# A change to a kernel

A Trainium2 kernel in raw Bass. Each change is traced through the code before it is run; then its result is given, and at the end why.

## The inputs

The reference program's inputs, by name, type and shape:

~~~text
x: float32 [1, 256, 256, 128]
L0_conv_single_mask: bool [1, 256]
L0_conv_ln_gamma: float32 [128]
L0_conv_ln_beta: float32 [128]
L0_conv_Wq: float32 [128, 128]
L0_conv_Wk: float32 [128, 128]
L0_conv_Wv: float32 [128, 128]
L0_conv_Wb: float32 [128, 4]
L0_conv_Wg: float32 [128, 128]
L0_conv_Wout: float32 [128, 128]
L1_conv_A_kernel: float32 [128, 7, 7]
L1_conv_B_kernel: float32 [128, 7, 7]
L1_conv_gate_A_kernel: float32 [128, 7, 7]
L1_conv_gate_B_kernel: float32 [128, 7, 7]
L1_conv_W_out: float32 [128, 128]
L1_conv_b_out: float32 [128]
~~~

## The kernel

This version passes the check below. Parts that the changes do not touch are left out, as marked.

~~~python
from contextlib import ExitStack
import concourse.bass as bass
from concourse import mybir
F32 = mybir.dt.float32
F16 = mybir.dt.float16
U8 = mybir.dt.uint8
U32 = mybir.dt.uint32
ALU = mybir.AluOpType
ACT = mybir.ActivationFunctionType
AX = mybir.AxisListType
ds = bass.ds
P = 128
C = 128
N = 256
HEADS, DH = 4, 32
G, GC = 32, 4
TAPS = 7
# ... lines 18 to 20 left out
WT = N // P
BH, BW = 8, 16
assert BH * BW == P
HB, WB = N // BH, N // BW
PITCH = BW + 2 * R
WROWS = BH + 2 * R
WIN = WROWS * PITCH
TAPROWS = TAPS * 2 * PITCH
# ... lines 29 to 34 stand in the diff
SROWS = 8
STRIPS = HB // SROWS
HPAD = N + 2 * BH
class Chain:
    def __init__(self, eng, sem, base=0):
        self.eng, self.sem, self.base, self.n = eng, sem, base, 0
    def link(self, ins):
        self.n += 1
        ins.then_inc(self.sem, 1)
    def wait(self):
        self.eng.wait_ge(self.sem, self.base + self.n)
    def step(self, ins):
        self.link(ins)
        self.wait()
def hold(eng, sem, value, passed):
    eng.wait_ge(sem, value)
    eng.sem_inc(passed, 1)
def bcast_rows(t, n):
    return t.unsqueeze(1).to_broadcast([t.shape[0], n, t.shape[1]])
def pair(t, step):
    return bass.AP(t.tensor, t.offset, [list(x) for x in t.ap[:-1]] + [[step, 2], list(t.ap[-1])])
def setup_stage(nc, d, b):
    with ExitStack() as ctx:
        def sem(name):
            return ctx.enter_context(nc.semaphore(name))
        def sb(name, shape, dt=F32):
            return ctx.enter_context(nc.sbuf_tensor(name, shape, dt))
# ... lines 62 to 72 stand in the diff
        block = ctx.enter_context(nc.Block())
        @block.sync
        def _(sp):
            for k, name in enumerate(("gB", "kB")):
                sp.dma_start(raw[:, k, :], d[name]).then_inc(raw_in, 16)
            for name in ("wq", "wk", "wv", "wg", "wo", "w2", "wb"):
                sp.dma_start(b[name][:, :], d[name]).then_inc(w_in, 16)
            sp.dma_start(b["gamma"][:, :], d["gamma"]).then_inc(w_in, 16)
            sp.dma_start(b["beta"][:, :], d["beta"]).then_inc(w_in, 16)
            sp.dma_start(b["bout"][:, :], d["bout"].partition_broadcast(P)).then_inc(w_in, 16)
            sp.dma_start(b["mask8"][:, :], d["mask"].partition_broadcast(P)).then_inc(w_in, 16)
            sp.wait_ge(w_in, 16 * 11)
            sp.wait_ge(peak_ready, 1)
            sp.dma_start(d["peaks"], peak[:, :]).then_inc(peaks_in, 16)
            sp.wait_ge(peaks_in, 16)
            sp.dma_start(peaks[:, :, :].rearrange("p c k -> p (c k)"),
                         d["peaks"].rearrange("c k -> (c k)").partition_broadcast(P)).then_inc(peaks_in, 16)
            sp.wait_ge(flat_ready, 5)
            sp.dma_start(d["flat"], flat[:, :, :]).then_inc(flat_out, 16)
            sp.wait_ge(flat_out, 16)
        @block.vector
        def _(dve):
            ch = Chain(dve, chain)
# ... lines 96 to 108 stand in the diff
            dve.wait_ge(flat_ready, 1)
            high, low = (flat[:, h, 0:TAPROWS].rearrange("p (t k u) -> p t k u", k=2, u=PITCH)[:, :, :, PITCH - TAPS:PITCH]
                         for h in range(2))
            for k in range(2):
                taps = scaled[:, k, :].rearrange("p (t u) -> p t u", u=TAPS)
                dve.tensor_copy(high[:, :, k, :], taps).then_inc(flat_ready, 1)
                dve.wait_ge(flat_ready, 2 + 2 * k)
                dve.tensor_tensor(low[:, :, k, :], taps, high[:, :, k, :],
                                  ALU.subtract).then_inc(flat_ready, 1)
        @block.gpsimd
        def _(pool):
            ch = Chain(pool, pool_chain)
            ch.link(pool.memset(b["ident"][:, :], 0.0))
# ... lines 122 to 127 left out
def stats_stage(nc, d, b):
# ... lines 129 to 132 left out
    with ExitStack() as ctx:
        def sem(name):
            return ctx.enter_context(nc.semaphore(name))
        def sb(name, shape):
            return ctx.enter_context(nc.sbuf_tensor(name, shape, F32))
# ... lines 138 to 145 left out
        used, chain, sp_passed = sem("st_used"), sem("st_chain"), sem("st_spp")
# ... lines 147 to 158 left out
        def _(dve):
# ... lines 160 to 173 left out
            dve.tensor_tensor(me[:, 1, :], me[:, 1, :], mv[:, :, 1], ALU.add).then_inc(me_ready, 1)
# ... lines 175 to 178 left out
            dve.tensor_scalar(rs[:, 2, :], rs[:, 1, :], GN_EPS, None, ALU.add).then_inc(var_ready, 1)
# ... lines 180 to 194 left out
def norm_stage(nc, d, b):
# ... lines 196 to 199 left out
    with ExitStack() as ctx:
        def sem(name):
            return ctx.enter_context(nc.semaphore(name))
        def sb(name, shape):
            return ctx.enter_context(nc.sbuf_tensor(name, shape, F32))
# ... lines 205 to 218 left out
        scaled, centred, mv_ready, rstd_ready, normed = (sem(f"no_{x}") for x in
                                                         ("scaled", "centred", "mv", "rstd", "normed"))
        z_psum, z_ready, b_psum, b_read = (sem(f"no_{x}") for x in ("zpsum", "zready", "bpsum", "bread"))
        pool_own, dve_own = sem("no_pool"), sem("no_dve")
        tr_ready, neg_ready = sem("no_tr"), sem("no_neg")
        tr_read = sem("no_trread")
        sp_passed, dve_passed, pool_passed = sem("no_spp"), sem("no_dvep"), sem("no_poolp")
# ... lines 226 to 268 left out
        def _(sp):
            for s in range(2):
                sp.dma_start(xt[s][:, :, :], xv[:, s * T:(s + 1) * T, :]).then_inc(loaded[s], 16)
            with sp.Fori(0, NQ // 2 - 1) as n:
                for s in range(2):
                    hold(sp, scaled, n * 2 + s + 1, sp_passed)
                    sp.dma_start(xt[s][:, :, :], xv[:, ds(n * (2 * T) + (2 + s) * T, T), :]).then_inc(loaded[s], 16)
        @block.gpsimd
        def _(pool):
            def scale(n, s, half, first):
# ... lines 279 to 281 left out
                pool.tensor_tensor(xn[s][:, :, :], xt[s][:, :, :], bcast_rows(b["gn_a"][:, :], T), ALU.mult)\
                    .then_inc(scaled, 1)
# ... lines 284 to 292 left out
        def _(dve):
# ... lines 294 to 304 left out
            dve.tensor_scalar(negm[:, :], b["mask8"][:, :], NEG, -NEG, ALU.mult, ALU.add).then_inc(neg_ready, 1)
            dve.wait_ge(b_read, NQ)
            for k in range(WT):
                for h in range(HEADS):
                    dve.tensor_copy(bias_q[:, k, h, :].rearrange("p (t m b) -> p t m b", t=WT, b=WB),
                                    bias_t[:, k, h, :].rearrange("p (b t m) -> p t m b", t=WT, b=WB)).then_inc(neg_ready, 1)
            dve.wait_ge(neg_ready, 1)
            for h in range(HEADS):
                dve.wait_ge(tr_ready, h + 1)
# ... lines 314 to 319 stand in the diff
            pe_transpose(pe, 1, 1)
            pe_bias(pe, 0, 0)
            pe_bias(pe, 1, 1)
# ... lines 323 to 328 left out
            pe.wait_ge(neg_ready, 1 + WT * HEADS)
            for h in range(HEADS):
                if h >= 2:
                    pe.wait_ge(tr_read, h - 1)
# ... lines 333 to 338 left out
        def _(act):
            def copy_out(n, s, m):
                for k in range(2):
                    act.wait_ge(z_psum, n * 2 + k + 1)
                    act.activation(zt[s][:, k * 512:(k + 1) * 512], zp[2 * s + k][:, :], ACT.Identity,
                                   bias=b["beta"][:, :], scale=b["gamma"][:, :]).then_inc(z_ready, 1)
                act.wait_ge(z_ready, n * 2 + 2)
                act.dma_start(d["znt"][:, ds(n * (T * P), T * P)], zt[s][:, :]).then_inc(stored[s], 16)
# ... lines 347 to 355 left out
def attention_stage(nc, d, b):
    xv = [d["x"][0].rearrange("r (b t m) c -> t r m b c", t=WT, m=BW // WT)[t] for t in range(WT)]
    nat = [d["x1"].rearrange("r (b t m) c -> t r m b c", t=WT, m=BW // WT)[t] for t in range(WT)]
# ... lines 359 to 378 stand in the diff
        rec = [sb(f"at_rec{s}", [P, WT * HEADS]) for s in range(2)]
        rb = [sb(f"at_rb{s}", [P, WT * HEADS, DH]) for s in range(2)]
        pt = [sb(f"at_pt{k}", [P, WT, N]) for k in range(2)]
        g1 = sb("at_g1", [P, N])
        og = [sb(f"at_og{s}", [P, N]) for s in range(2)]
        x1 = [sb(f"at_x1{s}", [P, WT, C]) for s in range(2)]
        dev = sb("at_dev", [P, WT, C])
# ... lines 386 to 426 stand in the diff
                for t in range(WT):
# ... lines 428 to 440 stand in the diff
            for s in range(2):
                sp.wait_ge(stored[s], N // 2 * STORES * 16)
        @block.tensor
        def _(pe):
            def project(r, u):
                s = u % 2
# ... lines 447 to 473 stand in the diff
                pe.wait_ge(p_ready, r * HEADS + (h + 1))
                if u >= 1 or h >= 2:
                    if h % 2 == 0:
# ... lines 477 to 484 left out
            def values(r, u, h):
                if h == 0:
                    pe.wait_ge(v_ready, r + 1)
                    if u >= 1:
                        pe.wait_ge(og_ready, r)
                if h % 2 == 0:
                    pe.wait_ge(pt_even, r * 2 + (h // 2 + 1))
                else:
# ... lines 493 to 499 stand in the diff
                pe.wait_ge(rb_ready, r + 1)
                for j in range(WT):
                    last = nc.tensor.transpose(or_ps[:, 1, j * P:(j + 1) * P],
                                               rb[u % 2][:, j * HEADS:(j + 1) * HEADS, :].rearrange("p h c -> p (h c)"),
                                               b["ident"][:, :])
                last.then_inc(r_done, 1)
            def output(r, u):
                pe.wait_ge(og_ready, r + 1)
                if u >= 1:
                    pe.wait_ge(x1_ready, r)
                for j in range(WT):
# ... lines 511 to 530 stand in the diff
                    values(i - 1, u - 1, HEADS - 1)
                    sums(i - 1, u - 1)
# ... lines 533 to 546 stand in the diff
                hold(dve, s_done, r * HEADS + (h + 1), dve_passed)
                for j in range(WT):
                    last = dve.tensor_tensor_reduce(out=probs[u % 2][:, h, j, :], in0=s_ps[h % 2][:, j, :],
                                                    in1=b["nbias"][:, j, h, :], scale=1.0, scalar=3.0e38,
                                                    op0=ALU.add, op1=ALU.min, accum_out=top[u % 2][:, j, h:h + 1])
                last.then_inc(s_read, 1)
            def copy_pt(r, u, h):
                dve.wait_ge(pt_done, r * HEADS + (h + 1))
                if u >= 1 or h >= 2:
                    dve.wait_ge(o_done, r * HEADS + (h - 1))
                dve.tensor_copy(pt[h % 2][:, :, :], pt_ps[h % 2][:, :, :]).then_inc(pt_odd, 1)
            def reciprocals(r, u):
                dve.wait_ge(p_ready, r * HEADS + HEADS)
                if u >= 2:
                    dve.wait_ge(rb_ready, r - 1)
                dve.reciprocal(rec[u % 2][:, :], tot[u % 2][:, :, :].rearrange("p t h -> p (t h)")).then_inc(rec_ready, 1)
# ... lines 563 to 569 stand in the diff
                if u >= 2:
                    dve.wait_ge(w_done, r - 1)
                dve.tensor_tensor(og[u % 2][:, :], g1[:, :], or_ps[:, 0, :], ALU.mult).then_inc(og_ready, 1)
            def residual(r, u):
                s = u % 2
                dve.wait_ge(w_done, r + 1)
                dve.wait_ge(x_in[s], (r + (2 - s)) * 16)
                if u >= 2:
                    dve.wait_ge(stored[s], (r - s) * (8 * STORES))
# ... lines 579 to 620 stand in the diff
                act.wait_ge(pt_done, r * HEADS + (h + 1))
# ... lines 622 to 638 stand in the diff
            def spread(r, u):
                pool.wait_ge(rec_ready, r + 1)
                if u >= 2:
# ... lines 642 to 666 stand in the diff
    SC = 1.0 / (N * N // P * GC)
    with ExitStack() as ctx:
        def sem(name):
            return ctx.enter_context(nc.semaphore(name))
        def sb(name, shape):
            return ctx.enter_context(nc.sbuf_tensor(name, shape, F32))
# ... lines 673 to 691 left out
        conv_ready, gates, b_ready, act_own, sp_ready, h_ready, t_done, ht_ready, o_done = (
# ... lines 693 to 695 left out
        def _(sp):
            sq = d["square"]
# ... lines 698 to 706 left out
            sp.dma_start(x1c[:, :], sq[R:R + TAPS, R:R + TAPS, :]).then_inc(small_in, 16)
# ... lines 708 to 715 left out
        def _(dve):
            ch = Chain(dve, chain)
            ch.step(dve.tensor_tensor(sums[:, :, :], b["acc"][:, :, 0:C], b["acc"][:, :, C:2 * C], ALU.add))
# ... lines 719 to 724 left out
            dve.tensor_scalar(rs[:, 2, :], rs[:, 1, :], GN_EPS, None, ALU.add).then_inc(var_ready, 1)
            ch.step(dve.tensor_tensor(m0[:, :], tot[:, 0, :], b["mean0"][:, :].rearrange("p (g c) -> p g c", c=GC)[:, :, 0],
                                      ALU.add))
# ... lines 728 to 734 left out
            ch.step(dve.tensor_tensor(patch[:, :, :], patch[:, :, :], bcast_rows(b["mean0"][0:K2, :], K2), ALU.subtract))
# ... lines 736 to 783 left out
def conv_stage(nc, d, b):
    TG = 8
    TGS = CCH // TG
    EG = 4
    SUB = 16
    SUBS = CCH // SUB
    EGS = SUB // EG
    XR = SROWS + 2
    XP = 2
# ... lines 793 to 795 left out
    with ExitStack() as ctx:
        def sem(name):
            return ctx.enter_context(nc.semaphore(name))
        def sb(name, shape, dt=F32):
            return ctx.enter_context(nc.sbuf_tensor(name, shape, dt))
# ... lines 801 to 811 left out
        centred, scaled, high_ready, low_ready, zeroed = (sem(f"cv_{x}") for x in ("cen", "sca", "hi", "lo", "zero"))
# ... lines 813 to 816 left out
        sp_passed, pool_passed, act_passed = sem("cv_spp"), sem("cv_poolp"), sem("cv_actp")
# ... lines 818 to 821 left out
        def _(sp):
            sp.sem_inc(low_ready, PIECES)
            def load(q, s, j):
                hold(sp, low_ready, q * (STRIPS * PIECES) + (s * PIECES + j + 1), sp_passed)
                v = d["x1h"][ds(q, 1), (s * SROWS + j * XP) * BH:(s * SROWS + (j + 1) * XP) * BH].squeeze(0)
                v = v.rearrange("(a h) m b c -> h m a (b c)", h=BH).rearrange("h m a x -> (h m) a x")
                sp.dma_start(raw[j][:, :, :, :].rearrange("p a b c -> p a (b c)"), v).then_inc(raw_in[j], 16)
            def sides(q, s):
                k = s % 2
                hold(sp, low_ready, q * (STRIPS * PIECES) + ((s + 2) * PIECES), sp_passed)
                for r in range(R):
                    for m, far, near in ((r, (0, WB - 1, 1, WB), (WB - 1, WB, 0, 1)),
                                         (BW - R + r, (1, WB, 0, WB - 1), (0, 1, WB - 1, WB))):
                        to = xl[k][m:m + (BH - 1) * BW + 1:BW].rearrange("p h a b c -> p (h a) b c")
                        of = xc[k][m:m + (BH - 1) * BW + 1:BW].rearrange("p h a b c -> p (h a) b c")
# ... lines 837 to 860 left out
        def _(pool):
# ... lines 862 to 865 left out
            with pool.Fori(0, NCC) as q:
                mean, scale = (b[name][:, ds(q * CCH, CCH)].unsqueeze(1).to_broadcast([P, XP * WB, CCH])
# ... lines 868 to 910 left out
        def split(eng, m, k, j, n):
            i = (k + 1) * PIECES + j
            x = xc[(k + 1) % 2][:, :, j * XP:(j + 1) * XP]
            of = raw[j][:, :, :, :]
# ... lines 915 to 923 left out
        def _(act):
            def gate(m, k, g):
                if g % EGS == 0:
                    act.wait_ge(stored[g // EGS], m * (2 * 16) + (k + 1) * 16)
                act.wait_ge(group_done, m * (2 * GPS) + ((k + 1) * GPS + g + 1))
                act.activation(h[g // EGS][:, g % EGS * EG:(g % EGS + 1) * EG, :].rearrange("p c (a b) -> p c a b", b=BW),
                               cp[g % EGS][:, :, :, 0, :], ACT.Sigmoid,
                               scale=b["kscale"][:, 0:1]).then_inc(gate_done, 1)
            def logarithm(m, k, v):
                n = m * (2 * SUBS) + (k * SUBS + v)
                act.wait_ge(mag_ready, n + 1)
                act.activation(soft[:, :, :], soft[:, :, :], ACT.Exp, scale=-1.0).then_inc(soft_own, 1)
                act.wait_ge(soft_own, n + 1)
                act.activation(soft[:, :, :], soft[:, :, :], ACT.Ln, bias=1.0).then_inc(soft_ready, 1)
            def store(n, m, k, v):
                act.wait_ge(h_ready, m * (2 * SUBS) + (k * SUBS + v + 1))
                act.dma_start(d["h"][n, :, v * SUB:(v + 1) * SUB, :] if isinstance(n, int) else
                              d["h"][ds(n, 1), :, v * SUB:(v + 1) * SUB, :].squeeze(0), h[v][:, :, :]).then_inc(stored[v], 16)
# ... lines 942 to 970 left out
        def _(dve):
            def hidden(m, k, g):
                dve.wait_ge(gate_done, m * (2 * GPS) + (k * GPS + g + 1))
                part = h[g // EGS][:, g % EGS * EG:(g % EGS + 1) * EG, :].rearrange("p c (a b) -> p c a b", b=BW)
                dve.scalar_tensor_tensor(part, cp[g % EGS][:, :, :, 1, :],
                                         b["kscale"][:, 1:2], part, ALU.mult, ALU.mult).then_inc(group_used, 1)
# ... lines 977 to 987 left out
            def steps(m, last):
                for k in range(2):
                    more = not (last and k == 1)
                    for g in range(GPS):
                        if more:
                            for j in SPLIT_BEFORE.get(g, ()):
                                split(dve, m, k, j, "low")
# ... lines 995 to 998 left out
            for j in range(PIECES):
                split(dve, 0, -1, j, "low")
            steps(0, False)
            with dve.Fori(1, STEPS // 2 - 1) as m:
                steps(m, False)
            steps(STEPS // 2 - 1, True)
# ... lines 1005 to 1011 stand in the diff
            return ctx.enter_context(nc.semaphore(name))
        def sb(name, shape):
            return ctx.enter_context(nc.sbuf_tensor(name, shape, F32))
        h = [sb(f"ou_h{s}", [P, C, P]) for s in range(2)]
        ht = [sb(f"ou_ht{s}", [P, QW * P]) for s in range(2)]
        res = [sb(f"ou_res{s}", [P, QW, C]) for s in range(RES)]
        eps = sb("ou_eps", [P, 1])
        tp = [ctx.enter_context(nc.psum_tensor(f"ou_tp{s}", [P, QW * P], F32)) for s in range(2)]
        op = [ctx.enter_context(nc.psum_tensor(f"ou_op{s}", [P, QW * C], F32)) for s in range(2)]
        h_in = [sem(f"ou_h_in{s}") for s in range(2)]
        res_in = [sem(f"ou_res_in{s}") for s in range(RES)]
        res_free = [sem(f"ou_res_free{s}") for s in range(RES)]
        t_done, ht_ready, o_done, o_ready, biased = (sem(f"ou_{x}") for x in ("t", "htr", "o", "or", "bia"))
        eps_ready, corner_out = sem("ou_epsr"), sem("ou_corner")
        sp_passed, pool_passed = sem("ou_spp"), sem("ou_poolp")
# ... lines 1027 to 1032 left out
        def _(sp):
            for r in range(RES):
                sp.sem_inc(res_free[r], 16)
            with sp.Fori(0, STRIPS // 2) as m:
                def load(i):
                    k = i % STEPS
                    hold(sp, res_free[k % RES], m * (2 * STEPS // RES * 16) + (i // RES + 1) * 16, sp_passed)
                    sp.dma_start(res[k % RES][:, :, :].rearrange("p w c -> p (w c)"), res_view(d["x1"], m * 2 + i // STEPS, k))\
                        .then_inc(res_in[k % RES], 16)
                for i in range(RES - 1):
                    load(i)
                for i in range(2 * STEPS):
# ... lines 1045 to 1047 left out
                    sp.dma_start(res_view(d["out"][0], m * 2 + i // STEPS, i % STEPS),
                                 res[i % RES][:, :, :].rearrange("p w c -> p (w c)")).then_inc(res_free[i % RES], 16)
            for r in range(RES):
                sp.wait_ge(res_free[r], (STRIPS * STEPS // RES + 1) * 16)
# ... lines 1052 to 1059 left out
        def _(pool):
            pool.memset(eps[:, :], scan * SP_EPS).then_inc(eps_ready, 1)
            with pool.Fori(0, STRIPS // 2) as m:
                for i in range(2 * STEPS):
                    r = res[i % RES]
                    hold(pool, res_in[i % RES], m * (2 * STEPS // RES * 16) + (i // RES + 1) * 16, pool_passed)
                    pool.tensor_tensor(r[:, :, :], r[:, :, :], bcast_rows(b["bout"][:, :], QW), ALU.add).then_inc(biased, 1)
        @block.tensor
        def _(pe):
            with pe.Fori(0, STRIPS // 2) as m:
                base = m * (2 * STEPS)
                def project(i):
                    pe.wait_ge(ht_ready, base + (i + 1))
                    if i >= 2:
                        pe.wait_ge(o_ready, base + (i - 1))
                    for j in range(QW):
                        last = nc.tensor.matmul(op[i % 2][:, (QW - 1 - j) * C:(QW - j) * C],
                                                ht[i % 2][:, j * P:(j + 1) * P], b["w2"][:, :], start=True, stop=True)
                    last.then_inc(o_done, 1)
# ... lines 1079 to 1092 left out
        def _(act):
            def load(n, s):
                for q in range(NCC):
                    act.dma_start(h[s][:, q * CCH:(q + 1) * CCH, :], d["h"][ds(n + q * STRIPS, 1)].squeeze(0))\
                        .then_inc(h_in[s], 16)
            def steps(m, more):
                for i in range(2 * STEPS):
                    act.wait_ge(t_done, m * (2 * STEPS) + (i + 1))
                    if i >= 2:
                        act.wait_ge(o_done, m * (2 * STEPS) + (i - 1))
# ... lines 1103 to 1113 left out
        def _(dve):
            with dve.Fori(0, STRIPS // 2) as m:
                for i in range(2 * STEPS):
                    r = res[i % RES][:, :, :].rearrange("p w c -> p (w c)")
                    dve.wait_ge(biased, m * (2 * STEPS) + (i + 1))
                    dve.wait_ge(o_done, m * (2 * STEPS) + (i + 1))
                    dve.tensor_tensor(r, r, op[i % 2][:, :], ALU.add).then_inc(o_ready, 1)
def block_attention_then_gated_convolution(nc, x, mask, gamma, beta, wq, wk, wv, wb, wg, wo,
                                           kA, kB, gB, w2, bout, taps, out):
    d = {
        "x": x, "mask": mask, "gamma": gamma.rearrange("(c o) -> c o", o=1), "beta": beta.rearrange("(c o) -> c o", o=1),
# ... lines 1125 to 1131 stand in the diff
        "square": nc.dram_tensor("corner_square", (2 * TAPS - 1, 2 * TAPS - 1, C), F32).ap(),
        "x1h": nc.dram_tensor("x1_halo", (NCC, HPAD, BW, WB, CCH), F32).ap(),
    }
    with ExitStack() as ctx:
        def sb(name, shape, dt=F32):
            return ctx.enter_context(nc.sbuf_tensor(name, shape, dt))
        b = {"w2": sb("w2", [C, C]), "bout": sb("bout", [P, C]), "ident": sb("ident", [P, P])}
        b["gn_a"], b["gn_b"], b["mean0"] = sb("gn_a", [P, C]), sb("gn_b", [P, C]), sb("mean0", [P, C])
        b["xscale"], b["kscale"] = sb("xscale", [P, C]), sb("kscale", [P, 2])
        b["corner"] = sb("corner", [TAPS * TAPS, C])
        middle = ctx.enter_context(ExitStack())
        with ExitStack() as inner:
            def sbi(name, shape, dt=F32, to=inner):
                return to.enter_context(nc.sbuf_tensor(name, shape, dt))
            b["mean_w"] = sbi("mean_w", [P, P], to=middle)
            b["acc"] = sbi("acc", [P, 2, WT * C], to=middle)
# ... lines 1148 to 1153 stand in the diff
            b["pow"] = sbi("pow", [P, 8])
            b["nbias"] = sbi("nbias", [P, WT, HEADS, N])
            setup_stage(nc, d, b)
            stats_stage(nc, d, b)
# ... lines 1158 to 1200 left out
~~~

## The check

Each version is built for the chip and then run in the instruction-level simulator with its race detector on. The run must end, and the outputs must be finite and agree with the reference within bounds. A version can fail by a data race, a semaphore race, a deadlock, NaN or inf, wrong values, a read of memory that it has not written, or a refusal by the build. The simulator fills memory that was never written with NaN and refuses most reads of bytes that still belong to an earlier tile.

## Change 1, to the kernel above

~~~diff
--- before.py
+++ after.py
@@ -29,6 +29,7 @@
 FLAT = TAPROWS + BW
 XSCALE = 16.0
 KTOP = 256.0
+QKTOP = 64.0
 EXPONENT = 0x7F800000
 CCH = 32
 NCC = C // CCH
@@ -62,11 +63,13 @@
         raw = sb("su_raw", [C, 2, TAPS * TAPS])
         scaled = sb("su_scaled", [C, 2, TAPS * TAPS])
         flat = sb("su_flat", [C, 2, FLAT], F16)
-        peak = sb("su_peak", [C, 2])
-        peaks = sb("su_peaks", [P, C, 2])
-        top = sb("su_top", [P, 2])
-        power = sb("su_power", [P, 2])
-        inv = sb("su_inv", [P, 2])
+        wabs = sb("su_wabs", [C, 2, C])
+        reach = sb("su_reach", [C, 3])
+        peak = sb("su_peak", [C, 4])
+        peaks = sb("su_peaks", [P, C, 4])
+        top = sb("su_top", [P, 4])
+        power = sb("su_power", [P, 4])
+        inv = sb("su_inv", [P, 4])
         w_in, pool_chain, chain = sem("w_in"), sem("su_pool"), sem("su_chain")
         raw_in, peak_ready, peaks_in, flat_ready, flat_out = (sem(f"su_{x}") for x in
                                                               ("raw", "peak", "peaks", "flat", "flato"))
@@ -96,13 +99,26 @@
             dve.memset(flat[:, :, :], 0.0).then_inc(flat_ready, 1)
             dve.wait_ge(raw_in, 32)
             ch.step(dve.scalar_tensor_tensor(scaled[:, :, :], raw[:, :, :], -1.0, raw[:, :, :], ALU.mult, ALU.max))
-            dve.tensor_reduce(peak[:, :], scaled[:, :, :], AX.X, ALU.max).then_inc(peak_ready, 1)
+            ch.link(dve.tensor_reduce(peak[:, 0:2], scaled[:, :, :], AX.X, ALU.max))
+            dve.wait_ge(w_in, 16 * 11)
+            for k, name in enumerate(("gamma", "beta")):
+                ch.link(dve.scalar_tensor_tensor(reach[:, k:k + 1], b[name][:, :], -1.0, b[name][:, :], ALU.mult, ALU.max))
+            for k, name in enumerate(("wq", "wk")):
+                ch.step(dve.scalar_tensor_tensor(wabs[:, k, :], b[name][:, :], -1.0, b[name][:, :], ALU.mult, ALU.max))
+            ch.link(dve.tensor_tensor(reach[:, 2:3], reach[:, 0:1], reach[:, 1:2], ALU.add))
+            ch.step(dve.tensor_reduce(peak[:, 2:4], wabs[:, :, :], AX.X, ALU.max))
+            dve.tensor_scalar(peak[:, 2:4], peak[:, 2:4], reach[:, 2:3], None, ALU.mult).then_inc(peak_ready, 1)
             dve.wait_ge(peaks_in, 32)
             ch.step(dve.tensor_reduce(top[:, :], peaks[:, :, :].rearrange("p c k -> p k c"), AX.X, ALU.max))
-            ch.step(dve.tensor_scalar(top[:, :], top[:, :], 1e-30, None, ALU.max))
+            ch.step(dve.tensor_scalar(top[:, :], top[:, :], 1e-9, None, ALU.max))
             ch.step(dve.tensor_scalar(power[:, :].bitcast(U32), top[:, :].bitcast(U32), EXPONENT, None, ALU.bitwise_and))
             ch.step(dve.reciprocal(inv[:, :], power[:, :]))
-            ch.step(dve.tensor_scalar(b["kscale"][:, :], power[:, :], 1.0 / (XSCALE * KTOP), None, ALU.mult))
+            ch.link(dve.tensor_scalar(b["kscale"][:, :], power[:, 0:2], 1.0 / (XSCALE * KTOP), None, ALU.mult))
+            for k, name, by in ((2, "wq", -QKTOP / float(DH) ** 0.5), (3, "wk", QKTOP)):
+                ch.link(dve.tensor_scalar(b[name][:, :], b[name][:, :], inv[:, k:k + 1], by, ALU.mult, ALU.mult))
+            for name, of, by in (("fs", power, 1.0 / QKTOP ** 2), ("fs_inv", inv, QKTOP ** 2)):
+                ch.link(dve.tensor_scalar(b[name][:, :], of[:, 2:3].to_broadcast([P, WT]), of[:, 3:4], by, ALU.mult, ALU.mult))
+            ch.link(dve.tensor_scalar(b["fs_neg"][:, :], power[:, 2:3], power[:, 3:4], -1.0 / QKTOP ** 2, ALU.mult, ALU.mult))
             for k in range(2):
                 ch.link(dve.tensor_scalar(scaled[:, k, :], raw[:, k, :], inv[:, k:k + 1], KTOP, ALU.mult, ALU.mult))
             dve.wait_ge(chain, ch.n)
@@ -314,6 +330,8 @@
                 for j in range(WT):
                     last = dve.tensor_tensor(b["nbias"][:, j, h, :], zp[h % 2][:, j * N:(j + 1) * N], negm[:, :], ALU.add)
                 last.then_inc(tr_read, 1)
+            dve.wait_ge(tr_read, HEADS)
+            dve.tensor_scalar(b["nbias"][:, :, :, :], b["nbias"][:, :, :, :], b["fs_inv"][:, 0:1], None, ALU.mult)
         @block.tensor
         def _(pe):
             pe_transpose(pe, 0, 0)
@@ -359,20 +377,23 @@
     def row_of(v, r):
         return v[r] if isinstance(r, int) else v[ds(r, 1)].squeeze(0)
     halo = [d["x1h"].rearrange("q r m b c -> r (m b) q c")[:, t * P:(t + 1) * P, :, :] for t in range(WT)]
-    QSCALE = -1.0 / float(DH) ** 0.5
+    AHEAD = 3
+    PAIRS = 3
+    PAIRINGS = ((0, 0), (0, 1), (1, 0), (1, 1))
     with ExitStack() as ctx:
         def sem(name):
             return ctx.enter_context(nc.semaphore(name))
-        def sb(name, shape):
-            return ctx.enter_context(nc.sbuf_tensor(name, shape, F32))
+        def sb(name, shape, dt=F32):
+            return ctx.enter_context(nc.sbuf_tensor(name, shape, dt))
         def pb(name, shape):
             return ctx.enter_context(nc.psum_tensor(name, shape, F32))
         znt = [sb(f"at_znt{s}", [P, N]) for s in range(2)]
         xin = [sb(f"at_x{s}", [P, WT, C]) for s in range(2)]
-        qt = [sb(f"at_q{s}", [P, N]) for s in range(2)]
-        kt = [sb(f"at_k{s}", [P, N]) for s in range(2)]
-        gt = [sb(f"at_gate{s}", [P, N]) for s in range(3)]
-        v = [sb(f"at_v{s}", [P, WT, C]) for s in range(3)]
+        qk = [sb(f"at_qk{s}", [P, 2, 2, 2, N], F16) for s in range(PAIRS)]
+        stack = [sb(f"at_stack{s}", [P, 2, HEADS, 2, N], F16) for s in range(PAIRS)]
+        gt = [sb(f"at_gate{s}", [P, N]) for s in range(6)]
+        v = [sb(f"at_v{s}", [P, WT, C]) for s in range(6)]
+        topf = [sb(f"at_topf{s}", [P, WT, HEADS]) for s in range(2)]
         probs = [sb(f"at_p{s}", [P, HEADS, WT, N]) for s in range(2)]
         top = [sb(f"at_top{s}", [P, WT, HEADS]) for s in range(2)]
         tot = [sb(f"at_tot{s}", [P, WT, HEADS]) for s in range(2)]
@@ -386,41 +407,68 @@
         sq = sb("at_sq", [P, WT, C])
         s_ps = [pb(f"at_s{k}", [P, WT, N]) for k in range(2)]
         pt_ps = [pb(f"at_ptp{k}", [P, WT, N]) for k in range(2)]
-        qg_ps, kv_ps, or_ps = pb("at_qg", [P, 2, N]), pb("at_kv", [P, 2, N]), pb("at_or", [P, 2, N])
+        qk_ps, gv_ps, or_ps = pb("at_qkp", [P, 2, N]), pb("at_gv", [P, 2, N]), pb("at_or", [P, 2, N])
         w_ps = pb("at_w", [P, 2, N])
         znt_in = [sem(f"at_znt_in{s}") for s in range(2)]
         x_in = [sem(f"at_x_in{s}") for s in range(2)]
         stored = [sem(f"at_stored{s}") for s in range(2)]
-        qg_done, kv_done = sem("at_qg_done"), sem("at_kv_done")
-        q_ready, k_ready, g_ready, v_ready = (sem(f"at_{x}_ready") for x in "qkgv")
+        split_out = [sem(f"at_split_out{s}") for s in range(PAIRS)]
+        stack_in = [sem(f"at_stack_in{s}") for s in range(PAIRS)]
+        qk_done, gv_done = sem("at_qk_done"), sem("at_gv_done")
+        high_ready, low_ready, g_ready, v_ready, topf_ready = (sem(f"at_{x}_ready") for x in ("high", "low", "g", "v", "topf"))
         s_done, s_read, p_ready = sem("at_s_done"), sem("at_s_read"), sem("at_p_ready")
         pt_done, pt_even, pt_odd, o_done = sem("at_pt_done"), sem("at_pt_even"), sem("at_pt_odd"), sem("at_o_done")
         rec_ready, rb_ready, r_done, og_ready = sem("at_rec"), sem("at_rb"), sem("at_r_done"), sem("at_og")
         g1_ready = sem("at_g1_ready")
         w_done, x1_ready, acc_done, pool_own = sem("at_w_done"), sem("at_x1_ready"), sem("at_acc"), sem("at_pool")
-        sp_passed, dve_passed = sem("at_spp"), sem("at_dvep")
+        sp_passed, dve_passed, pool_passed = sem("at_spp"), sem("at_dvep"), sem("at_poolp")
         STORES = 4
         block = ctx.enter_context(nc.Block())
         def rows(eng, step):
             lead = 4
             body = 6
-            turns = (N - 1 - lead) // body
+            turns = (N - AHEAD - lead) // body
             for i in range(lead):
-                step(i, i)
+                step(i, i, 0)
             with eng.Fori(0, turns) as m:
                 for u in range(body):
-                    step(m * body + (lead + u), lead + u)
+                    step(m * body + (lead + u), lead + u, m)
             for i in range(lead + turns * body, N + 2):
-                step(i, i)
-        def full(i):
-            return isinstance(i, int)
+                step(i, i, 0)
+        def before(i, n):
+            return not isinstance(i, int) or i < n
         @block.sync
         def _(sp):
-            sp.dma_start(znt[0][:, :], d["znt"][:, 0:N]).then_inc(znt_in[0], 16)
-            sp.dma_start(znt[1][:, :], d["znt"][:, N:2 * N]).then_inc(znt_in[1], 16)
+            def load(r, u):
+                sp.dma_start(znt[u % 2][:, :], d["znt"][:, ds(r * N, N)]).then_inc(znt_in[u % 2], 16)
+            def keep(r, u):
+                k = u // 2 % PAIRS
+                hold(sp, low_ready, r + 1, sp_passed)
+                for h in range(HEADS):
+                    sp.dma_start(d["split"][k, :, :, :, h].rearrange("p x a n -> p (x a) n"),
+                                 qk[k][h * DH:(h + 1) * DH, :, :, :, :].rearrange("p x a r n -> p (x a) (r n)"))\
+                        .then_inc(split_out[k], 16)
+            def spread(r, u, t):
+                k, turn = u // 2 % PAIRS, u // (2 * PAIRS)
+                hold(sp, split_out[k], t * (HEADS * 16) + (turn + 1) * (HEADS * 16), sp_passed)
+                if u >= 2 * PAIRS:
+                    hold(sp, s_done, r * HEADS - (2 * PAIRS - 1) * HEADS, sp_passed)
+                for g, (query, key) in enumerate(PAIRINGS):
+                    of = d["split"][k, :, 0, query]
+                    size = HEADS * 2 * N
+                    both = bass.AP(of.tensor, of.offset, [list(of.ap[0]), [(2 + key - query) * size, 2], [1, size]])
+                    sp.dma_start(stack[k][g * DH:(g + 1) * DH].rearrange("p x h r n -> p x (h r n)"), both)\
+                        .then_inc(stack_in[k], 16)
+            load(0, 0)
+            load(1, 1)
             for t in range(2):
                 for j in range(WT):
                     sp.dma_start(xin[t][:, j, :], row_of(xv[j], t)).then_inc(x_in[t], 16)
+            for r in range(AHEAD):
+                sp.wait_ge(gv_done, r + 1)
+                load(r + 2, r)
+                if r % 2:
+                    keep(r, r)
             def store(r, u):
                 s = u % 2
                 hold(sp, x1_ready, r + 1, sp_passed)
@@ -428,13 +476,18 @@
                     sp.dma_start(row_of(nat[t], r), x1[s][:, t, :]).then_inc(stored[s], 16)
                     sp.dma_start(row_of(halo[t], r + BH), x1[s][:, t, :].rearrange("p (q c) -> p q c", c=CCH))\
                         .then_inc(stored[s], 16)
-            def step(i, u):
-                if not full(i) or i + 2 < N:
-                    hold(sp, kv_done, i + 1, sp_passed)
-                    sp.dma_start(znt[u % 2][:, :], d["znt"][:, ds(i * N + 2 * N, N)]).then_inc(znt_in[u % 2], 16)
+            def step(i, u, t):
+                if (u + AHEAD) % 2 == 0 and before(i, N - AHEAD + 1):
+                    spread(i + AHEAD - 1, u + AHEAD - 1, t)
+                if before(i, N - AHEAD):
+                    hold(sp, gv_done, i + (AHEAD + 1), sp_passed)
+                    if before(i, N - AHEAD - 2):
+                        load(i + (AHEAD + 2), u + AHEAD + 2)
+                    if (u + AHEAD) % 2:
+                        keep(i + AHEAD, u + AHEAD)
                 if u >= 2:
                     store(i - 2, u)
-                    if not full(i) or i < N:
+                    if before(i, N):
                         for j in range(WT):
                             sp.dma_start(xin[u % 2][:, j, :], row_of(xv[j], i)).then_inc(x_in[u % 2], 16)
             rows(sp, step)
@@ -447,27 +500,25 @@
                 pe.wait_ge(znt_in[s], (r + (2 - s)) * 8)
                 queries = znt[s][:, :].rearrange("p (b t m) -> p t m b", t=WT, m=BW // WT)
                 if u >= 1:
-                    pe.wait_ge(g_ready, r)
-                nc.tensor.matmul(qg_ps[:, 0, :], b["wq"][:, :], queries, start=True, stop=True)
-                nc.tensor.matmul(qg_ps[:, 1, :], b["wg"][:, :], queries, start=True, stop=True).then_inc(qg_done, 1)
+                    pe.wait_ge(low_ready, r)
+                nc.tensor.matmul(qk_ps[:, 0, :], b["wq"][:, :], queries, start=True, stop=True)
+                nc.tensor.matmul(qk_ps[:, 1, :], b["wk"][:, :], znt[s][:, :], start=True, stop=True).then_inc(qk_done, 1)
                 if u >= 1:
                     pe.wait_ge(v_ready, r)
-                nc.tensor.matmul(kv_ps[:, 0, :], b["wk"][:, :], znt[s][:, :], start=True, stop=True)
+                nc.tensor.matmul(gv_ps[:, 0, :], b["wg"][:, :], queries, start=True, stop=True)
                 for t in range(WT):
-                    last = nc.tensor.matmul(kv_ps[:, 1, t * P:(t + 1) * P], znt[s][:, t * P:(t + 1) * P], b["wv"][:, :],
+                    last = nc.tensor.matmul(gv_ps[:, 1, t * P:(t + 1) * P], znt[s][:, t * P:(t + 1) * P], b["wv"][:, :],
                                             start=True, stop=True)
-                last.then_inc(kv_done, 1)
-            def scores(r, u, h):
-                s = u % 2
+                last.then_inc(gv_done, 1)
+            def scores(r, u, h, t):
+                k, row = u // 2 % PAIRS, u % 2
                 if h == 0:
-                    pe.wait_ge(q_ready, r + 1)
-                    pe.wait_ge(k_ready, r + 1)
+                    pe.wait_ge(stack_in[k], t * (len(PAIRINGS) * 16) + (u // (2 * PAIRS) + 1) * (len(PAIRINGS) * 16))
                 if u >= 1 or h >= 2:
                     pe.wait_ge(s_read, r * HEADS + (h - 1))
-                lo = h * DH
                 for j in range(WT):
-                    last = nc.tensor.matmul(s_ps[h % 2][:, j, :], qt[s][lo:lo + DH, j * P:(j + 1) * P], kt[s][lo:lo + DH, :],
-                                            start=True, stop=True)
+                    last = nc.tensor.matmul(s_ps[h % 2][:, j, :], stack[k][:, 0, h, row, j * P:(j + 1) * P],
+                                            stack[k][:, 1, h, row, :], start=True, stop=True)
                 last.then_inc(s_done, 1)
             def transposes(r, u, h):
                 s = u % 2
@@ -493,7 +544,7 @@
                     pe.wait_ge(pt_odd, r * 2 + (h // 2 + 1))
                 lo = h * DH
                 for k in range(WT):
-                    last = nc.tensor.matmul(or_ps[lo:lo + DH, 0, :], v[u % 3][:, k, lo:lo + DH], pt[h % 2][:, k, :],
+                    last = nc.tensor.matmul(or_ps[lo:lo + DH, 0, :], v[u % 6][:, k, lo:lo + DH], pt[h % 2][:, k, :],
                                             start=(k == 0), stop=(k == WT - 1), tile_position=(0, lo))
                 last.then_inc(o_done, 1)
             def sums(r, u):
@@ -511,20 +562,20 @@
                     last = nc.tensor.matmul(w_ps[:, 0, j * P:(j + 1) * P], og[u % 2][:, j * P:(j + 1) * P], b["wo"][:, :],
                                             start=True, stop=True)
                 last.then_inc(w_done, 1)
-            project(0, 0)
-            def step(i, u):
-                now = not full(i) or i < N
-                back = u >= 1 and (not full(i) or i - 1 < N)
+            for r in range(AHEAD):
+                project(r, r)
+            def step(i, u, t):
+                back = u >= 1 and before(i, N + 1)
                 for h in range(HEADS):
-                    if now:
-                        scores(i, u, h)
+                    if before(i, N):
+                        scores(i, u, h, t)
                     if back:
                         transposes(i - 1, u - 1, h)
                         if h >= 1:
                             values(i - 1, u - 1, h - 1)
                     if h == 2:
-                        if not full(i) or i + 1 < N:
-                            project(i + 1, u + 1)
+                        if before(i, N - AHEAD):
+                            project(i + AHEAD, u + AHEAD)
                         if u >= 2:
                             output(i - 2, u - 2)
                 if back:
@@ -533,14 +584,16 @@
             rows(pe, step)
         @block.vector
         def _(dve):
-            def key_value(r, u):
-                dve.wait_ge(kv_done, r + 1)
-                if u >= 2:
-                    dve.wait_ge(s_done, (r - 1) * HEADS)
-                dve.tensor_copy(kt[u % 2][:, :], kv_ps[:, 0, :]).then_inc(k_ready, 1)
-                if u >= 3:
-                    dve.wait_ge(o_done, (r - 2) * HEADS)
-                dve.tensor_copy(v[u % 3][:, :, :].rearrange("p t c -> p (t c)"), kv_ps[:, 1, :]).then_inc(v_ready, 1)
+            def low_part(r, u):
+                part = qk[u // 2 % PAIRS][:, :, :, u % 2, :].rearrange("p x a n -> p a x n")
+                dve.wait_ge(high_ready, r + 1)
+                dve.tensor_tensor(part[:, 1], qk_ps[:, :, :], part[:, 0], ALU.subtract).then_inc(low_ready, 1)
+            def value(r, u):
+                dve.wait_ge(gv_done, r + 1)
+                dve.wait_ge(g_ready, r + 1)
+                if u >= 6:
+                    dve.wait_ge(o_done, (r - 5) * HEADS)
+                dve.tensor_copy(v[u % 6][:, :, :].rearrange("p t c -> p (t c)"), gv_ps[:, 1, :]).then_inc(v_ready, 1)
             def bias_max(r, u, h):
                 if u >= 2:
                     dve.wait_ge(pt_done, r * HEADS + (h + 1 - 2 * HEADS))
@@ -563,7 +616,7 @@
             def gate(r, u):
                 dve.wait_ge(r_done, r + 1)
                 dve.wait_ge(g_ready, r + 1)
-                dve.scalar_tensor_tensor(g1[:, :], gt[u % 3][:, :], 1.0, or_ps[:, 1, :], ALU.add, ALU.mult)\
+                dve.scalar_tensor_tensor(g1[:, :], gt[u % 6][:, :], 1.0, or_ps[:, 1, :], ALU.add, ALU.mult)\
                     .then_inc(g1_ready, 1)
                 dve.wait_ge(g1_ready, r + 1)
                 dve.wait_ge(o_done, r * HEADS + HEADS)
@@ -579,42 +632,45 @@
                     dve.wait_ge(acc_done, r - 1)
                 dve.tensor_tensor(x1[s][:, :, :].rearrange("p t c -> p (t c)"), w_ps[:, 0, :],
                                   xin[s][:, :, :].rearrange("p t c -> p (t c)"), ALU.add).then_inc(x1_ready, 1)
-            key_value(0, 0)
-            def step(i, u):
-                now = not full(i) or i < N
-                back = u >= 1 and (not full(i) or i - 1 < N)
+            for r in range(AHEAD):
+                low_part(r, r)
+                value(r, r)
+            def step(i, u, t):
+                back = u >= 1 and before(i, N + 1)
                 if back:
                     reciprocals(i - 1, u - 1)
                 for h in range(HEADS):
-                    if now:
+                    if before(i, N):
                         bias_max(i, u, h)
                     if back and h % 2:
                         copy_pt(i - 1, u - 1, h)
-                    if h == 2:
-                        if not full(i) or i + 1 < N:
-                            key_value(i + 1, u + 1)
-                        if u >= 2:
-                            residual(i - 2, u - 2)
+                    if h == 2 and u >= 2:
+                        residual(i - 2, u - 2)
+                    if h == 3 and before(i, N - AHEAD):
+                        low_part(i + AHEAD, u + AHEAD)
+                        value(i + AHEAD, u + AHEAD)
                 if back:
                     gate(i - 1, u - 1)
             rows(dve, step)
         @block.scalar
         def _(act):
-            def query_gate(r, u):
-                act.wait_ge(qg_done, r + 1)
-                if u >= 2:
-                    act.wait_ge(s_done, (r - 1) * HEADS)
-                act.activation(qt[u % 2][:, :], qg_ps[:, 0, :], ACT.Copy, scale=QSCALE).then_inc(q_ready, 1)
-                if u >= 3:
-                    act.wait_ge(g1_ready, r - 2)
-                act.activation(gt[u % 3][:, :], qg_ps[:, 1, :], ACT.Tanh, scale=0.5).then_inc(g_ready, 1)
+            def high_part(r, u):
+                act.wait_ge(qk_done, r + 1)
+                if u >= 2 * PAIRS:
+                    act.wait_ge(s_done, (r - (2 * PAIRS - 1)) * HEADS)
+                act.activation(qk[u // 2 % PAIRS][:, :, 0, u % 2, :], qk_ps[:, :, :], ACT.Copy).then_inc(high_ready, 1)
+            def gate(r, u):
+                act.wait_ge(gv_done, r + 1)
+                if u >= 6:
+                    act.wait_ge(g1_ready, r - 5)
+                act.activation(gt[u % 6][:, :], gv_ps[:, 0, :], ACT.Tanh, scale=0.5).then_inc(g_ready, 1)
             def exponentials(r, u, h):
-                act.wait_ge(s_read, r * HEADS + (h + 1))
+                act.wait_ge(topf_ready, r * HEADS + (h + 1))
                 if u >= 2 and h == 0:
                     act.wait_ge(rec_ready, r - 1)
                 for j in range(WT):
                     row = probs[u % 2][:, h, j, :]
-                    last = act.activation(row, row, ACT.Exp, scale=-1.0, bias=top[u % 2][:, j, h:h + 1],
+                    last = act.activation(row, row, ACT.Exp, scale=b["fs_neg"][:, :], bias=topf[u % 2][:, j, h:h + 1],
                                           accum_out=tot[u % 2][:, j, h:h + 1])
                 last.then_inc(p_ready, 1)
             def copy_pt(r, u, h):
@@ -622,17 +678,19 @@
                 if u >= 1 or h >= 2:
                     act.wait_ge(o_done, r * HEADS + (h - 1))
                 act.activation(pt[h % 2][:, :, :], pt_ps[h % 2][:, :, :], ACT.Copy).then_inc(pt_even, 1)
-            query_gate(0, 0)
-            def step(i, u):
-                now = not full(i) or i < N
-                back = u >= 1 and (not full(i) or i - 1 < N)
+            for r in range(AHEAD):
+                high_part(r, r)
+                gate(r, r)
+            def step(i, u, t):
+                back = u >= 1 and before(i, N + 1)
                 for h in range(HEADS):
                     if back and h % 2 == 0:
                         copy_pt(i - 1, u - 1, h)
-                    if now:
+                    if before(i, N):
                         exponentials(i, u, h)
-                    if h == 2 and (not full(i) or i + 1 < N):
-                        query_gate(i + 1, u + 1)
+                    if h == 2 and before(i, N - AHEAD):
+                        high_part(i + AHEAD, u + AHEAD)
+                        gate(i + AHEAD, u + AHEAD)
             rows(act, step)
         @block.gpsimd
         def _(pool):
@@ -642,25 +700,41 @@
                     pool.wait_ge(r_done, r - 1)
                 pool.tensor_tensor(rb[u % 2][:, :, :], rec[u % 2][:, :].unsqueeze(2).to_broadcast([P, WT * HEADS, DH]),
                                    b["half"][:, :].rearrange("p (a c) -> p a c", c=DH), ALU.mult).then_inc(rb_ready, 1)
-            def accumulate(r, u):
+            def top_scaled(r, u, h):
+                hold(pool, s_read, r * HEADS + (h + 1), pool_passed)
+                if u >= 2:
+                    pool.wait_ge(p_ready, r * HEADS + (h + 1 - 2 * HEADS))
+                pool.tensor_tensor(topf[u % 2][:, :, h], top[u % 2][:, :, h], b["fs"][:, :], ALU.mult).then_inc(topf_ready, 1)
+            def accumulate(r, u, part):
                 s = u % 2
-                pool.wait_ge(x1_ready, r + 1)
-                pool.tensor_tensor(dev[:, :, :], x1[s][:, :, :], bcast_rows(b["mean0"][:, :], WT), ALU.subtract)\
-                    .then_inc(acc_done, 1)
-                pool.wait_ge(acc_done, r + 1)
-                pool.tensor_tensor(sq[:, :, :], dev[:, :, :], dev[:, :, :], ALU.mult).then_inc(pool_own, 1)
-                pool.tensor_tensor(b["acc"][:, 0, :], b["acc"][:, 0, :], dev[:, :, :].rearrange("p t c -> p (t c)"), ALU.add)\
-                    .then_inc(pool_own, 1)
-                pool.wait_ge(pool_own, r * 3 + 2)
-                pool.tensor_tensor(b["acc"][:, 1, :], b["acc"][:, 1, :], sq[:, :, :].rearrange("p t c -> p (t c)"), ALU.add)\
-                    .then_inc(pool_own, 1)
-                pool.wait_ge(pool_own, r * 3 + 3)
-            def step(i, u):
-                if u >= 1 and (not full(i) or i - 1 < N):
+                flat_dev, flat_sq = (x[:, :, :].rearrange("p t c -> p (t c)") for x in (dev, sq))
+                if part == 0:
+                    pool.wait_ge(x1_ready, r + 1)
+                    if u >= 1:
+                        pool.wait_ge(pool_own, r * 3)
+                    pool.tensor_tensor(dev[:, :, :], x1[s][:, :, :], bcast_rows(b["mean0"][:, :], WT), ALU.subtract)\
+                        .then_inc(acc_done, 1)
+                elif part == 1:
+                    pool.wait_ge(acc_done, r + 1)
+                    pool.tensor_tensor(sq[:, :, :], dev[:, :, :], dev[:, :, :], ALU.mult).then_inc(pool_own, 1)
+                elif part == 2:
+                    pool.tensor_tensor(b["acc"][:, 0, :], b["acc"][:, 0, :], flat_dev, ALU.add).then_inc(pool_own, 1)
+                else:
+                    pool.wait_ge(pool_own, r * 3 + 2)
+                    pool.tensor_tensor(b["acc"][:, 1, :], b["acc"][:, 1, :], flat_sq, ALU.add).then_inc(pool_own, 1)
+            def step(i, u, t):
+                if u >= 1 and before(i, N + 1):
                     spread(i - 1, u - 1)
-                if u >= 2:
-                    accumulate(i - 2, u - 2)
+                for h in range(HEADS):
+                    if before(i, N):
+                        top_scaled(i, u, h)
+                    if u >= 3 and h < HEADS - 1:
+                        accumulate(i - 3, u - 3, h + 1)
+                    if u >= 2 and h == HEADS - 1:
+                        accumulate(i - 2, u - 2, 0)
             rows(pool, step)
+            for part in range(1, 4):
+                accumulate(N - 1, N - 1, part)
 def corner_stage(nc, d, b):
     K2 = TAPS * TAPS
     S = 2 * TAPS - 1
@@ -1005,7 +1079,7 @@
 def output_stage(nc, d, b):
     QW = 4
     STEPS = P // QW
-    RES = 4
+    RES = 8
     scan = 1.0 - 0.5 ** 8
     with ExitStack() as ctx:
         def sem(name):
@@ -1125,7 +1199,8 @@
         "wq": wq, "wk": wk, "wv": wv, "wb": wb, "wg": wg, "wo": wo, "w2": w2, "kA": kA, "bout": bout,
         "kB": kB, "gB": gB, "taps": taps, "out": out,
         "flat": nc.dram_tensor("flat_kernels", (C, 2, FLAT), F16).ap(),
-        "peaks": nc.dram_tensor("kernel_peaks", (C, 2), F32).ap(),
+        "split": nc.dram_tensor("split_queries_keys", (3, DH, 2, 2, HEADS, 2 * N), F16).ap(),
+        "peaks": nc.dram_tensor("peaks", (C, 4), F32).ap(),
         "h": nc.dram_tensor("hidden", (NCC * STRIPS, P, CCH, P), F32).ap(),
         "znt": nc.dram_tensor("zn_transposed", (C, N * N), F32).ap(),
         "x1": nc.dram_tensor("x1_rows", (N, N, C), F32).ap(),
@@ -1148,6 +1223,7 @@
             for name in ("wq", "wk", "wv", "wg", "wo"):
                 b[name] = sbi(name, [C, C])
             b["wb"] = sbi("wb", [C, HEADS])
+            b["fs"], b["fs_inv"], b["fs_neg"] = sbi("fs", [P, WT]), sbi("fs_inv", [P, WT]), sbi("fs_neg", [P, 1])
             b["gamma"], b["beta"] = sbi("gamma", [C, 1]), sbi("beta", [C, 1])
             b["mask8"] = sbi("mask8", [P, N], U8)
             b["half"] = sbi("half", [P, N])
~~~

### Trace

1. Hunks in order.
 - `QKTOP` constant added.
 - Setup: `wabs`, `reach`, and `peak`, `peaks`, `top`, `power`, `inv` widened to 4.
 - Setup DVE: takes maxima of wq/wk, scales `wq`/`wk` in place, writes `fs`, `fs_inv`, `fs_neg`.
 - Norm: waits `tr_read`, scales `nbias` by `fs_inv`.
 - Attention buffers: `qk` and `stack` (3 pairs each, fp16), `gt` and `v` grow to 6, `topf` added; PSUM `qk_ps`, `gv_ps` renamed; semaphores `split_out[3]`, `stack_in[3]`, `high_ready`, `low_ready`, `topf_ready`.
 - `rows`: steps take a third argument, lookahead AHEAD=3.
 - SP: `load`, `keep`, `spread`, a new prologue and a new `step`.
 - PE: `project` 3 rows ahead, `scores` from `stack`.
 - DVE/ACT: `low_part`, `value`, `high_part`, `gate`, exponentials with `fs_neg`.
 - Pool: `top_scaled`, `accumulate` split in parts.
 - Output: RES 4 to 8. DRAM: `split`, `peaks` (C,4). `fs*` tensors declared.

2. Setup order. Is `peak` complete before SP stores it? `peak[:, 0:2]` is only linked, but the later `ch.step(dve.tensor_reduce(peak[:, 2:4], ...))` waits for all links of the chain. The final in-place multiply carries `.then_inc(peak_ready, 1)`, and SP waits on it. `reach[:, 0:2]` is covered by the wq/wk steps. `w_in` at 176 matches 7+4 DMAs. The in-place scaling of `wq` comes after `wabs` read it, and `dve.wait_ge(chain, ch.n)` follows. Closed.

3. Scaling arithmetic. q carries -64/sqrt(32)/pq, k carries 64/pk, so the raw score equals the true negative score times 4096/(pq·pk). That factor is `fs_inv`, applied to `nbias`; `fs_neg` and `topf` undo it in the exponential. The signs agree. With the floor of 1e-9, `fs_inv` stays near 1e22 at most. `NEG` stands in left-out lines, so its product is not formed here.

4. Norm. `dve.wait_ge(tr_read, HEADS)` stands before the in-place multiply of `nbias`, so its four writers have finished. No later read inside this stage is printed after it.

5. Space. Attention SBUF per partition: qk 3×4096, stack 3×8192, gt and v 12×1024 together are 49152 bytes, against 10240 before for qt, kt, gt, v; the remainder is some 33 KiB plus constants, far below the limit. PSUM: s 2, pt 2, qk, gv, or, w make 8 banks of 2 KiB. Output stage: h 131072, ht 8192 at most, res 16384. It fits.

6. Index mapping. lead=4, body=6, turns=(256-3-4)//6=41, so the loop covers i=4..249 and the static tail 250..257. In the loop i=6m+u with u=4..9, so `u // 2 % 3` and `u % 6` are consistent with the row, and `t + u // 6` equals the row's turn. `scores` for row 0 (u=0, t=0) uses k=0 and waits `stack_in[0]` ≥ 0+1·64.

7. Who raises `stack_in[0]` to 64? Only SP's `spread` increments it: `.then_inc(stack_in[k], 16)`, four DMAs a call, k=`u // 2 % PAIRS`. Rows 0 and 1 form pair 0, so a call with u=0 or 1 is needed. (Pool's own `spread` is another function and writes `rb`.)

8. SP prologue by hand. `load(0, 0)`, `load(1, 1)`, the `xin` loads, then `for r in range(AHEAD)`:
 - r=0: wait gv_done ≥ 1, load(2).
 - r=1: wait gv_done ≥ 2, load(3), `keep(1, 1)`, which waits low_ready ≥ 2 and writes d["split"][0] with four DMAs on `split_out[0]`.
 - r=2: wait gv_done ≥ 3, load(4).
 
 No `spread` is called. These printed lines run without a gap up to `def store`.

9. SP steps by hand. Condition: `if (u + AHEAD) % 2 == 0 and before(i, N - AHEAD + 1)`, then `spread(i + AHEAD - 1, ...)`.
 - i=0: (0+3)%2=1, no spread. Next `hold(sp, gv_done, 4, ...)`, then load(5), keep(3).
 - i=1: 4%2=0, spread(3, 3): k=3//2%3=1, raising `stack_in[1]`.
 - i=3: spread(5), k=2.
 - i=5: spread(7), k=0, the first touch of `stack_in[0]`, holding pair 3's data.
 
 Row 1 would need i=-1. Pair 0 is therefore never gathered into `stack[0]`.

10. Could something let PE go on regardless? PE: `project(0..2)` in its prologue. Project(0) waits znt_in[0] ≥ 16; project(1) waits znt_in[1] ≥ 16, low_ready ≥ 1 and v_ready ≥ 1; project(2) waits znt_in[0] ≥ 32, met by load(2). ACT `high_part`/`gate` and DVE `low_part`/`value` meet these, so gv_done reaches 3. Then step(0): h=0, `scores(0, 0, 0, 0)` waits `stack_in[0]` ≥ 64 while it holds 0. `project(3)`, which would bring gv_done to 4, stands after the scores of h=0..2 in the same queue.

11. The cycle. SP in step 0 holds on gv_done ≥ 4. PE, which alone increments gv_done, stands at `stack_in[0]`. SP's first call that touches index 0 is in step 5. DVE waits s_done ≥ 1 in `bias_max(0, 0, 0)`, ACT waits topf_ready, Pool waits s_read. None of these raises gv_done or `stack_in[0]`. It does not depend on timing.

12. Does a fault fire earlier? Prologue accesses: ACT reads `gv_ps[:, 0]` and DVE reads `gv_ps[:, 1]` of the same bank, but `value` waits `g_ready` ≥ r+1 first; the Trainium skill says two engines on one bank and quadrant collide, so that wait matters and is present. `low_part` waits `high_ready` likewise, and takes one PSUM input only. PE reuses `qk_ps` after low_ready and `gv_ps` after v_ready. `znt` is reloaded only after gv_done of its reader, and matmuls complete in program order as the Trainium skill states, so the earlier q/k matmuls are done. `keep(1)` reads `qk[0]` after low_ready ≥ 2, both rows. Nothing races here.

13. Access patterns of the split. `both` steps (2+key-query)·4096 over two operands with runs of 4096, which stays within d["split"][k] for all four pairings. Operand legality raises no refusal.

14. Remaining places. Output stage with RES=8: 32%8=0, so slot i%8 agrees in all users, and the final wait (4·32/8+1)·16 matches 16 stores plus the initial credit per slot. Pool: `accumulate` parts 1 to 3 run one step after part 0, with x1 reuse waiting on `acc_done`. These matter only if attention gets past row 0.

15. Weighing. The stages before attention look sound on the printed lines. The missing gather of rows 0 and 1 is certain on every schedule: PE would stop at the first score, with SP stopped on gv_done 4. The forecast is a hang at attention's row 0.

Verdict before the run: it deadlocks (chance of passing: 3 in 100).

### Result

The version deadlocked.

~~~text
DeadlockException: Deadlock detected!
simulate(): machine quiescent with 29 timeline(s) still parked — deadlock:
  core 0 I-1252: parked on SemWait { wait: SyncWait { sync_type: semaphore, id: 151, ant_name: Some("at_gv_done"), wait_mode: sem_ge_imm, wait_value: Some(4), wait_reg: None }, receive_overhead_ns: 0 }
  core 0 I-1722: parked on SemWait { wait: SyncWait { sync_type: semaphore, id: 147, ant_name: Some("at_stack_in0"), wait_mode: sem_ge_imm, wait_value: Some(64), wait_reg: None }, receive_overhead_ns: 29 }
  core 0 I-2926: parked on SemWait { wait: SyncWait { sync_type: semaphore, id: 157, ant_name: Some("at_s_done"), wait_mode: sem_ge_imm, wait_value: Some(1), wait_reg: None }, receive_overhead_ns: 11 }
  core 0 I-3817: parked on SemWait { wait: SyncWait { sync_type: semaphore, id: 156, ant_name: Some("at_topf_ready"), wait_mode: sem_ge_imm, wait_value: Some(1), wait_reg: None }, receive_overhead_ns: 8 }
[cut]
~~~

## Trying a fix

Trace steps 8 to 11 found this: I-1722 waits for at_stack_in0 at 64, which only the missing gather of rows 0 and 1 can raise, and I-1252 waits for at_gv_done at 4 behind it. The sync prologue must gather that pair after `keep(1, 1)`.

~~~diff
--- before.py
+++ after.py
@@ -470,4 +470,5 @@
                 if r % 2:
                     keep(r, r)
+            spread(AHEAD - 2, AHEAD - 2, 0)
             def store(r, u):
                 s = u % 2
~~~

The added `spread(1, 1, 0)` waits for 64 on `split_out[0]`, supplied by `keep(1, 1)`, and its four DMAs raise `stack_in[0]` to 64. The next gather into that slot, of row 7, waits for 128 and for `s_done` at 8, so the counts stay aligned. Its wait needs no later load. The risk is a fault in the rows that the hang concealed, or in the numbers or the enlarged output ring; the printed counts there agree. Chance of passing: 80 in 100.

The patched version passed the check.

The run confirms that the one added gather ends the hang and that no later wait or value fails this check; the patched version was not run on a chip. It cures the fault, supplying data and count, and gives up no part of the change. Directly after `keep(r, r)` would also do. In the cause, "only the missing gather" is too strong: row 7's gather raises that semaphore too, but the sync queue cannot reach it.

## Why change 1 failed

The deciding rule, from the code, is that a wait ends only if enough increments can come that do not themselves depend on it. Before the change, `query_gate(0, 0)` and `key_value(0, 0)` stood ahead of the loop and raised `q_ready` and `k_ready`, all that the first score awaited. A chip would hang as well (not run): the Trainium skill's page on hangs names unsatisfiable semaphore waits as a usual cause.

The trace in hindsight. The forecast was right, and steps 7 to 11 decided it; they hold against the message and the printed lines.

Two counts are loose: step 4's `nbias` has eight writers, two per head with the increment on the second, and step 13's 4096 holds only in bytes, since the code's `size` is 4·2·256 = 2048 fp16 elements. Step 3 leaves `NEG` open and step 14 rests partly on left-out output lines. The patched version passed, so none of the matters in steps 3, 5, 12, 13 and 14 hid a further fault for this check. The trace named no second fault.

To carry over. When a change adds lookahead with a prologue and a parity-guarded hand-off in the steady loop, list the first call for each slot and confirm that each slot the first consumer waits on is filled, by the prologue or by the loop, before the producer's own queue can block behind that consumer.
